# A change to a kernel

A Trainium2 kernel in raw Bass. Each change is traced through the code before it is run; then its result is given, and at the end why.

## The inputs

The reference program's inputs, by name, type and shape:

~~~text
x: float32 [1250, 768]
src: int32 [21250]
dst: int32 [21250]
edge_type_8: int32 [21250]
L0_gnn_W1: float32 [8, 768, 768]
L0_gnn_root1: float32 [768, 768]
L0_gnn_b1: float32 [768]
L0_gnn_W2: float32 [8, 768, 768]
L0_gnn_root2: float32 [768, 768]
L0_gnn_b2: float32 [768]
~~~

## The kernel

This version passes the check below. Parts that the changes do not touch are left out, as marked.

~~~python
import math
from contextlib import ExitStack
import concourse.bass as bass
from concourse import mybir
def rgcn_residual_layernorm(nc, x, src, dst, etype, w_all, b1, b2, out):
    f32, f32r, bf16, i32 = mybir.dt.float32, mybir.dt.float32r, mybir.dt.bfloat16, mybir.dt.int32
    ALU, ACT, AX = mybir.AluOpType, mybir.ActivationFunctionType, mybir.AxisListType
    N, D = x.shape
    E = src.shape[0]
    Q = w_all.shape[0]
    R = Q // 2 - 1
    P = 128
    K = D // P
    HALF = D // 2
    T = -(-N // P)
    ROWS = [min(P, N - t * P) for t in range(T)]
    LOG_P = P.bit_length() - 1
    EP = max(p for p in range(1, P + 1) if E % p == 0)
    EJ = E // EP
    NB = R * T
    SEG = 2 * T
    def bucket_tiles(t):
        mean = ROWS[t] * E / N / R
        return math.ceil((mean + 3 * math.sqrt(mean)) / P)
    BT = bucket_tiles(0)
    BT_LAST = bucket_tiles(T - 1)
    assert all(bucket_tiles(t) == BT for t in range(T - 1)) and BT_LAST <= BT
    RT = BT * (T - 1) + BT_LAST
    MAIN = R * RT
    SPILL = -(-E // P)
    COLS = MAIN + SPILL
    FIRST = [BT * t for t in range(T)]
    END = FIRST[1:] + [RT]
    SLOT = [i % BT for i in range(RT)]
    NSPLIT = BT
    NRAW = 6
    RAW_USES = [len(range(s, RT, NRAW)) for s in range(NRAW)]
    IDX_CUT = (RT + 1) // 2
    STEPS = 2 * T
    BANKS = 4
    CJ = 10
    CHUNKS = EJ // CJ
    ROOT1 = R // 2
    MEAN1 = R
    ROOT2 = R + 1
    MEAN2 = Q - 1
    NEAR = 5
    EPS = 1e-5
    assert T % 2 == 0 and STEPS % BANKS == 0 and EJ % CJ == 0 and CHUNKS <= STEPS and R == 8 and T == 10
    ctx = ExitStack()
    with ctx:
        def sb(name, shape, dt=f32):
            return ctx.enter_context(nc.sbuf_tensor(name, shape, dt))
        def sem(name):
            return ctx.enter_context(nc.semaphore(name))
        y = nc.dram_tensor("y", (R * N, D), f32).ap()
        table = nc.dram_tensor("edge_table", (P * COLS, 2), i32).ap()
# ... lines 58 to 75 left out
        before = sb("before", [P, P], bf16)
# ... lines 77 to 94 left out
        def at(name, shape, dt, offset):
            return nc.alloc_sbuf_tensor_at(name, shape, dt, offset=base + offset * 4)
        A0, G0, X0 = 0, T * D, (T + NRAW + 2 * NSPLIT) * D
        acc = at("acc", [P, T, D], f32, A0)
        raw = at("raw", [P, NRAW, D], f32, G0)
        g_high = at("g_high", [P, NSPLIT, D], f32r, G0 + NRAW * D)
        g_low = at("g_low", [P, NSPLIT, D], f32r, G0 + (NRAW + NSPLIT) * D)
        x_rows = at("x_rows", [P, 2, D], f32, X0)
        is_key = at("is_key", [EP, NB, EJ], bf16, G0)
        assert NB * EJ * 2 <= (NRAW + 2 * NSPLIT) * D * 4
        ranks = at("ranks", [EP, SEG, EJ], f32, A0)
        go_on = at("go_on", [EP, SEG, EJ], bf16, A0 + SEG * EJ)
        EF = A0 + -(-SEG * EJ * 3 // 16) * 8
        edge_f = at("edge_f", [EP, 12, EJ], f32, EF)
        assert EF + 12 * EJ <= T * D
        dst_hot = at("dst_hot", [EP, 2, CJ, P], bf16, X0)
        assert 2 * CJ * P * 2 <= 2 * D * 4
        prod = ctx.enter_context(nc.psum_tensor("prod", [P, BANKS, 512], f32))
        agg = ctx.enter_context(nc.psum_tensor("agg", [P, 2, 2, 512], f32))
        consts_set = sem("consts_set")
        keys_loaded = sem("keys_loaded")
        x_copied = sem("x_copied")
        relu_done = sem("relu_done")
        h_stored = sem("h_stored")
        x_loaded = [sem(f"x_loaded{s}") for s in range(2)]
        bias_loaded = sem("bias_loaded")
        table_cleared = sem("table_cleared")
        dve_step = sem("dve_step")
        pool_step = sem("pool_step")
        rows_counted = sem("rows_counted")
        rows_summed = sem("rows_summed")
        flags_counted = sem("flags_counted")
        flags_summed = sem("flags_summed")
        positions_ready = sem("positions_ready")
        scattered = sem("scattered")
        table_loaded = sem("table_loaded")
        index_loaded = sem("index_loaded")
        hot_ready = sem("hot_ready")
        chunk_counted = sem("chunk_counted")
        transposed = sem("transposed")
        h_high_ready = sem("h_high_ready")
        h_low_ready = sem("h_low_ready")
        w_loaded = sem("w_loaded")
        w_high_ready = sem("w_high_ready")
        w_low_ready = sem("w_low_ready")
        prod_done = sem("prod_done")
        y_staged = sem("y_staged")
        y_stored = [sem(f"y_stored{s}") for s in range(BANKS)]
        root_kept = sem("root_kept")
        raw_loaded = [sem(f"raw_loaded{s}") for s in range(NRAW)]
        high_ready = sem("high_ready")
        low_ready = sem("low_ready")
        one_hot_ready = sem("one_hot_ready")
        tile_used = sem("tile_used")
        bucket_added = sem("bucket_added")
        residual_loaded = [sem(f"residual_loaded{s}") for s in range(2)]
        x_biased = sem("x_biased")
        residual_added = sem("residual_added")
        var_ready = sem("var_ready")
        std_ready = sem("std_ready")
        normed = sem("normed")
        out_stored = sem("out_stored")
        spill_copied = [sem(f"spill_copied{l}") for l in range(2)]
        spill_shifted = [sem(f"spill_shifted{l}") for l in range(2)]
        spill_loaded = [sem(f"spill_loaded{l}") for l in range(2)]
        spill_high = [sem(f"spill_high{l}") for l in range(2)]
        spill_low = [sem(f"spill_low{l}") for l in range(2)]
        spill_hot = [sem(f"spill_hot{l}") for l in range(2)]
        spill_summed = [sem(f"spill_summed{l}") for l in range(2)]
        spill_added = [sem(f"spill_added{l}") for l in range(2)]
        spill_averaged = [sem(f"spill_averaged{l}") for l in range(2)]
        spill_turned = [sem(f"spill_turned{l}") for l in range(2)]
        spill_turned_high = [sem(f"spill_turned_high{l}") for l in range(2)]
        spill_turned_low = [sem(f"spill_turned_low{l}") for l in range(2)]
        spill_multiplied = [sem(f"spill_multiplied{l}") for l in range(2)]
        def unit(q, h):
            return 2 * q + h
        def stored_before(layer, r):
            return layer * (R - 1) + r - 1
        def two_relations(g, r):
            return lambda s: [("sum", g + s // T, r + s // T, s % T)]
        def one_relation(g, r):
            return lambda s: [("sum", g, r, t) for t in range(T) if s == min(2 * t + 3, STEPS - 1)]
        def averaging(g, r, n):
            def actions(s):
                todo = [("sum", g, r, s - 2)] if 2 <= s < T + 2 else []
                for t in ((s - T - 1,) if s < STEPS - 1 else (T - 2, T - 1)):
                    if t >= 0:
                        todo.append(("average", g + 1, 0, t))
                    if t >= 1:
                        todo.append(("turn", n, None, t - 1))
                return todo
            return actions
        def completing(s):
            todo = [("turn", 1, None, T - 1)] if s == 0 else []
            todo.append(("sum", R - 2 + s // T, R - 2 + s // T, s % T))
            return todo + ([("turn", 2, None, s - T - 1)] if s > T else [])
        def last_turn(s):
            return [("turn", 2, None, T - 1)] if s == 0 else []
        def finishing(s):
            if s == 0:
                return [("turn", 3, None, T - 1)]
            return [("sum", 2 * R - 1, R - 1, s - 3)] if 3 <= s < T + 3 else []
        SPILL_STEP = (T - 1, 2)
        def banks(shift, turning=False):
            return lambda s: 2 + s % 2 if turning and s >= T else (s + shift) % BANKS
        block = ctx.enter_context(nc.Block())
        @block.sync
        def _(sp):
            def load_unit(q, h):
                u = unit(q, h)
                if not (isinstance(q, int) and u == 0):
                    sp.wait_ge(w_high_ready, u)
                    sp.wait_ge(w_low_ready, u)
                w = w_all[bass.ds(q, 1), :, h * HALF:(h + 1) * HALF].rearrange("o (k p) n -> p (o k) n", p=P)
                sp.dma_start(w_raw[:], w).then_inc(w_loaded, 16)
            def store_y(yc, r, s):
                h, t = divmod(s, T)
                sp.wait_ge(y_staged, STEPS * yc + s + 1)
                sp.dma_start(y[bass.ds(r * N + t * P, ROWS[t]), h * HALF:(h + 1) * HALF],
                             y_stage[0:ROWS[t], s % BANKS, :]).then_inc(y_stored[s % BANKS], 16)
            def relation(q, yc, r):
                for s in range(STEPS):
                    store_y(yc, r, s)
                    if s == 4:
                        load_unit(q + 1, 0)
                    if s == 14:
                        load_unit(q + 1, 1)
            for n, a in enumerate((dst, etype, src)):
                sp.dma_start(edge_i[:, n, :], a.rearrange("(p j) -> p j", p=EP)).then_inc(keys_loaded, 16)
            load_unit(0, 0)
            for t in range(T):
                if t >= 2:
                    sp.wait_ge(transposed, 2 * (t - 1))
                sp.dma_start(x_rows[0:ROWS[t], t % 2, :],
                             x[t * P:t * P + ROWS[t], :]).then_inc(x_loaded[t % 2], 16)
            load_unit(0, 1)
            for n, b in enumerate((b1, b2)):
                sp.dma_start(bias[:, n, :], b.rearrange("(o n) -> o n", o=1).to_broadcast([P, D]))\
                    .then_inc(bias_loaded, 16)
            sp.wait_ge(consts_set, 1)
            sp.dma_start(table.rearrange("(p c) w -> p (c w)", p=P),
                         edges[:].rearrange("p c w -> p (c w)")).then_inc(table_cleared, 16)
            sp.dma_start(y[0:N, :], x).then_inc(x_copied, 16)
            with sp.Fori(0, ROOT1) as q:
                relation(q, q, q + 1)
            load_unit(ROOT1 + 1, 0)
            sp.wait_ge(scattered, 16 * EJ)
            sp.dma_start(edges[:].rearrange("p c w -> p (c w)"),
                         table.rearrange("(p c) w -> p (c w)", p=P)).then_inc(table_loaded, 16)
            load_unit(ROOT1 + 1, 1)
            with sp.Fori(ROOT1 + 1, R) as q:
                relation(q, q - 1, q)
            load_unit(ROOT2, 0)
            load_unit(ROOT2, 1)
            for t in range(T):
                sp.wait_ge(relu_done, t + 1)
                sp.dma_start(y[t * P:t * P + ROWS[t], :], acc[0:ROWS[t], t, :]).then_inc(h_stored, 16)
            load_unit(ROOT2 + 1, 0)
            load_unit(ROOT2 + 1, 1)
            sp.wait_ge(transposed, 4 * T)
            for t in range(T):
                if t >= 2:
                    sp.wait_ge(residual_added, t - 1)
                sp.dma_start(x_rows[0:ROWS[t], t % 2, :],
                             x[t * P:t * P + ROWS[t], :]).then_inc(residual_loaded[t % 2], 16)
                for s in (2 * t, 2 * t + 1):
                    store_y(R - 1, 1, s)
                    if s == 4:
                        load_unit(ROOT2 + 2, 0)
                    if s == 14:
                        load_unit(ROOT2 + 2, 1)
            with sp.Fori(2, R) as r:
                relation(r + ROOT2, stored_before(1, r), r)
            for t in range(T):
                sp.wait_ge(normed, t + 1)
                sp.dma_start(out[t * P:t * P + ROWS[t], :], acc[0:ROWS[t], t, :]).then_inc(out_stored, 16)
            sp.wait_ge(out_stored, 16 * T)
        @block.gpsimd
        def _(pool):
            steps = [0]
            def link(ins):
                steps[0] += 1
                ins.then_inc(pool_step, 1)
                pool.wait_ge(pool_step, steps[0])
# ... lines 280 to 294 left out
            def low_of_unit(q, h):
                u = unit(q, h)
                pool.wait_ge(w_high_ready, u + 1)
                pool.tensor_tensor(w_low[:, h], w_raw[:], w_high[:, h].bitcast(f32), ALU.subtract)\
                    .then_inc(w_low_ready, 1)
            def wait_both(semaphore, value):
                value = value if isinstance(value, int) else pool.snap(pool.to_reg(value))
                pool.wait_ge(table_loaded, 16)
                pool.wait_ge(semaphore, value)
            def load_index(part, r, count):
                buf, first = ((index_a, 0), (index_b, IDX_CUT))[part]
                n = buf.shape[1]
                pool.tensor_copy(buf[:], edges[:, bass.ds(r * RT + first, n), 0]).then_inc(index_loaded, 1)
                wait_both(index_loaded, count)
            def wait_y(layer, r):
                for s in range(BANKS):
                    pool.wait_ge(y_stored[s], 16 * (STEPS // BANKS) * (stored_before(layer, r) + 1))
            def gather(g, r, i, written, following):
# ... lines 313 to 315 left out
                if i == NRAW + 1:
                    load_index(1, r, 2 * g + 2)
                if i == IDX_CUT + NRAW + 1 and following is not None:
                    load_index(0, following, 2 * g + 3)
                col = index_a[:, i:i + 1] if i < IDX_CUT else index_b[:, i - IDX_CUT:i - IDX_CUT + 1]
                pool.indirect_dma_start(raw[:, slot, :], None, y[0:written * N, :],
                                        bass.IndirectOffsetOnAxis(ap=col, axis=0),
                                        bounds_check=row_limit, oob_is_err=False)\
                    .then_inc(raw_loaded[slot], 16)
            def gather_relation(g, r, following, written=R):
                for i in range(RT):
                    gather(g, r, i, written, following)
            def gather_spilled(layer, g):
                pool.wait_ge(low_ready, NRAW + RT * g)
                n = pool.value_load(spill_n[0:1, 0:1], min_val=0, max_val=SPILL)
                with pool.If(n > 0):
                    wait_y(layer, R - 1)
                    with pool.Fori(0, n) as i:
                        pool.wait_ge(spill_added[layer], NB * i + 1)
                        pool.tensor_copy(spill_index[:], edges[:, bass.ds(i + MAIN, 1), 0])\
                            .then_inc(spill_copied[layer], 1)
                        wait_both(spill_copied[layer], i + 1)
                        pool.indirect_dma_start(raw[:, 0, :], None, y,
                                                bass.IndirectOffsetOnAxis(ap=spill_index[:], axis=0),
                                                bounds_check=row_limit, oob_is_err=False)\
                            .then_inc(spill_loaded[layer], 16)
                    pool.wait_ge(spill_added[layer], NB * n + 1)
                pool.end_ifs()
            for u in range(NEAR):
                low_of_unit(u // 2, u % 2)
            pool.wait_ge(table_cleared, 16)
            pool.wait_ge(positions_ready, 1)
            for j in range(EJ):
                pool.indirect_dma_start(table, bass.IndirectOffsetOnAxis(ap=position[:, j:j + 1], axis=0),
                                        payload[:, j, :], None).then_inc(scattered, 16)
            pool.wait_ge(scattered, 16 * EJ)
            pool.wait_ge(chunk_counted, CHUNKS)
            link(pool.memset(raw[:], 0.0))
            pool.wait_ge(table_loaded, 16)
            load_index(0, 1, 1)
            pool.wait_ge(x_copied, 16)
            wait_y(0, ROOT1)
            with pool.Fori(0, ROOT1) as g:
                gather_relation(g, g + 1, g + 2, ROOT1 + 1)
            wait_y(0, ROOT1 + 1)
            gather_relation(R - 4, R - 3, 0, R - 2)
            gather_relation(R - 3, 0, R - 2, R - 2)
            wait_y(0, R - 2)
            gather_relation(R - 2, R - 2, R - 1, R - 1)
            gather_spilled(0, R - 1)
            wait_y(0, R - 1)
            gather_relation(R - 1, R - 1, 1)
            for t in range(T):
                pool.wait_ge(residual_loaded[t % 2], 16 * (t // 2 + 1))
                pool.wait_ge(bias_loaded, 32)
                pool.tensor_tensor(x_rows[:, t % 2, :], x_rows[:, t % 2, :], bias[:, 1, :], ALU.add)\
                    .then_inc(x_biased, 1)
            with pool.Fori(1, R - 2) as r:
                wait_y(1, r)
                gather_relation(r + R - 1, r, r + 1)
            wait_y(1, R - 2)
            gather_relation(2 * R - 3, R - 2, 0)
            pool.wait_ge(h_stored, 16 * T)
            gather_relation(2 * R - 2, 0, R - 1)
            gather_spilled(1, 2 * R - 1)
            wait_y(1, R - 1)
            gather_relation(2 * R - 1, R - 1, None)
        @block.scalar
        def _(act):
            def high_of_unit(q, h):
                u = unit(q, h)
                act.wait_ge(w_loaded, 16 * (u + 1))
                if not (isinstance(q, int) and q == 0):
                    act.wait_ge(prod_done, T * (u - 1))
                act.activation(w_high[:, h], w_raw[:], ACT.Copy).then_inc(w_high_ready, 1)
            def high_of_tile(g, i):
                slot = i % NRAW
                act.wait_ge(raw_loaded[slot], 16 * (RAW_USES[slot] * g + i // NRAW + 1))
                prev = i - NSPLIT if i >= NSPLIT else max(range(SLOT[i], RT, NSPLIT)) - RT
                act.wait_ge(tile_used, NSPLIT + RT * g + prev + 1)
                act.activation(g_high[:, SLOT[i], :], raw[:, slot, :], ACT.Copy).then_inc(high_ready, 1)
            def bucket(g, t):
                for i in range(FIRST[t], END[t]):
                    high_of_tile(g, i)
            def high_of_turn(n, t):
                for hh in range(2):
                    u = 2 * T * n + 2 * t + hh
                    act.wait_ge(transposed, u + 1)
                    bank = hh if n else u % BANKS
                    act.activation(h_high[:, 3 * hh:3 * hh + 3, t * P:(t + 1) * P],
                                   prod[:, bank, 0:HALF].rearrange("p (k n) -> p k n", n=P), ACT.Copy)\
                        .then_inc(h_high_ready, 1)
            def relu(t):
                act.wait_ge(bucket_added, 2 + T * (R - 1) + t + 1)
                act.wait_ge(root_kept, STEPS + T + t + 1)
                act.activation(acc[:, t, :], acc[:, t, :], ACT.Relu).then_inc(relu_done, 1)
            def stage_y(yc, k, s, bank):
                act.wait_ge(prod_done, k + 1)
                if not (isinstance(yc, int) and yc == 0 and s < BANKS):
                    act.wait_ge(y_stored[s % BANKS], 16 * ((STEPS // BANKS) * yc + s // BANKS))
                act.activation(y_stage[:, s % BANKS, :], prod[:, bank, 0:HALF], ACT.Copy)\
                    .then_inc(y_staged, 1)
            def matrix(q, yc, bank, actions=lambda s: [], more=True, spilled=None):
                for s in range(STEPS):
                    todo = actions(s)
                    sums = [a for a in todo if a[0] != "turn"]
                    for n, (what, a, _, t) in enumerate(sums[:1] + [("stage", 0, 0, 0)] + [a for a in todo if a not in sums[:1]]):
                        if what == "stage":
                            if yc is not None:
                                stage_y(yc, STEPS * q + s, s, bank(s))
                        elif what == "turn":
                            if a == 2:
                                relu(t)
                            high_of_turn(a, t)
                        else:
                            bucket(a, t)
                    if s == 1:
                        high_of_unit(q, 1)
                    if s == 11 and more:
                        high_of_unit(q + 1, 0)
                    if spilled and s == SPILL_STEP[spilled[0]]:
                        high_spilled(*spilled)
            def high_spilled(layer, g):
                act.wait_ge(positions_ready, 1)
                act.wait_ge(tile_used, NSPLIT + RT * g)
                n = act.value_load(spill_n[0:1, 0:1], min_val=0, max_val=SPILL)
                with act.If(n > 0):
                    with act.Fori(0, n) as i:
                        act.wait_ge(spill_loaded[layer], i * 16 + 16)
                        act.activation(g_high[:, 0, :], raw[:, 0, :], ACT.Copy).then_inc(spill_high[layer], 1)
                        for t in range(T):
                            act.wait_ge(spill_turned[layer], i * T + t + 1)
                            act.activation(g_high[:, 1, :].rearrange("p (c n) -> p c n", c=2),
                                           prod[:, 0:2, 0:HALF], ACT.Copy).then_inc(spill_turned_high[layer], 1)
                act.end_ifs()
            high_of_unit(0, 0)
            for t in range(T):
                high_of_turn(0, t)
            matrix(0, 0, banks(0))
            with act.Fori(1, ROOT1) as q:
                matrix(q, q, banks(0))
            high_of_unit(ROOT1, 1)
            high_of_unit(ROOT1 + 1, 0)
            with act.Fori(ROOT1 + 1, R - 1) as q:
                matrix(q, q - 1, banks(0), two_relations(2 * q - 2 * ROOT1 - 2, 0))
            matrix(R - 1, R - 2, banks(0, True), averaging(R - 4, None, 1))
            matrix(MEAN1, None, None, completing, spilled=(0, R - 1))
            matrix(ROOT2, None, None, last_turn)
            matrix(ROOT2 + 1, R - 1, banks(2))
            with act.Fori(2, R - 1) as r:
                matrix(r + ROOT2, stored_before(1, r), banks(2), one_relation(r + R - 2, None))
            matrix(MEAN2 - 1, 2 * R - 3, banks(2, True), averaging(2 * R - 3, None, 3))
            matrix(MEAN2, None, None, finishing, more=False, spilled=(1, 2 * R - 1))
            for t in range(T):
                act.wait_ge(var_ready, t + 1)
                act.activation(std[:, t % 2, 0:1], moments[:, t % 2, 1:2], ACT.Sqrt, bias=eps[:])\
                    .then_inc(std_ready, 1)
        @block.tensor
        def _(pe):
            def transpose_half(read, u, bank):
                for k in range(3):
                    c = 3 * (u % 2) + k
                    mm = pe.transpose(prod[:, bank, k * P:(k + 1) * P], read[:, c * P:(c + 1) * P], identity[:])
                mm.then_inc(transposed, 1)
            def product(q, h, t, bank):
                n = K * 3
                for k in range(K):
                    for left, right in ((h_high, w_high), (h_high, w_low), (h_low, w_high)):
                        n -= 1
                        mm = pe.matmul(prod[:, bank, 0:HALF], left[:, k, t * P:(t + 1) * P], right[:, h, k, :],
                                       start=(k == 0 and left is h_high and right is w_high), stop=(n == 0))
                return mm
            def unit_ready(q, h):
                pe.wait_ge(w_high_ready, unit(q, h) + 1)
                pe.wait_ge(w_low_ready, unit(q, h) + 1)
            def step(q, s, bank, free):
                h, t = divmod(s, T)
                if t == 0:
                    unit_ready(q, h)
                for wait in free:
                    pe.wait_ge(*wait)
                product(q, h, t, bank).then_inc(prod_done, 1)
            def bucket(g, t):
                par = t % 2
                pe.wait_ge(bucket_added, T * g + t + 1)
                pe.wait_ge(one_hot_ready, T * g + t + 1)
                last = END[t] - 1
                for i in range(FIRST[t], END[t]):
                    pe.wait_ge(low_ready, NRAW + RT * g + i + 1)
                    for part in (g_high, g_low):
                        for c in range(2):
                            mm = pe.matmul(agg[:, par, c, 0:HALF], one_hot[:, par, i - FIRST[t], :],
                                           part[:, SLOT[i], c * HALF:(c + 1) * HALF],
                                           start=(i == FIRST[t] and part is g_high),
                                           stop=(i == last and part is g_low), skip_group_check=True)
                    mm.then_inc(tile_used, 1)
            def sum_rows():
                pe.wait_ge(rows_counted, 1)
                pe.matmul(agg[:, 1, 0, 0:NB], before[0:EP, :], small_bf[0:EP, 1, :], start=True, stop=True)\
                    .then_inc(rows_summed, 1)
            def sum_flags():
                pe.wait_ge(flags_counted, 1)
                pe.matmul(agg[:, 1, 0, 0:1], before[0:EP, :], small_bf[0:EP, 2, 0:1], start=True, stop=True)
                pe.matmul(agg[:, 1, 1, 0:1], ones[0:EP, :], small_bf[0:EP, 2, 0:1], start=True, stop=True)\
                    .then_inc(flags_summed, 1)
            def sum_spilled(layer, g):
                kept_steps = STEPS * (1 + 2 * layer) + SPILL_STEP[layer] + 1
                q = (MEAN1, MEAN2)[layer]
                pe.wait_ge(positions_ready, 1)
                pe.wait_ge(bucket_added, 2 + T * g)
                n = pe.value_load(spill_n[0:1, 0:1], min_val=0, max_val=SPILL)
                def sum_bucket(i, key):
                    pe.wait_ge(spill_low[layer], i + 1)
                    pe.wait_ge(spill_hot[layer], i * NB + key + 1)
                    for part in (g_high, g_low):
                        for c in range(2):
                            mm = pe.matmul(agg[:, 0, c, 0:HALF], one_hot[:, 0, 0, :],
                                           part[:, 0, c * HALF:(c + 1) * HALF],
                                           start=part is g_high, stop=part is g_low, skip_group_check=True)
                    mm.then_inc(spill_summed[layer], 1)
                with pe.If(n > 0):
                    pe.wait_ge(root_kept, kept_steps)
                    pe.wait_ge(h_low_ready, 2 * T * (2 + 2 * layer))
                    unit_ready(q, 1)
                    with pe.Fori(0, n) as i:
                        for t in range(T):
                            sum_bucket(i, t)
                            pe.wait_ge(spill_averaged[layer], i * T + t + 1)
                            for c in range(K):
                                mm = pe.transpose(prod[:, c // 3, c % 3 * P:(c % 3 + 1) * P],
                                                  x_rows[:, 0, c * P:(c + 1) * P], identity[:])
                            mm.then_inc(spill_turned[layer], 1)
                            pe.wait_ge(spill_turned_low[layer], i * T + t + 1)
                            for h in range(2):
                                for k in range(K):
                                    cut = slice(k * P, (k + 1) * P)
                                    for left, right in ((g_high, w_high), (g_high, w_low), (g_low, w_high)):
                                        mm = pe.matmul(prod[:, 2 + h, 0:HALF], left[:, 1, cut], right[:, h, k, :],
                                                       start=(k == 0 and left is g_high and right is w_high),
                                                       stop=(k == K - 1 and left is g_low))
                            mm.then_inc(spill_multiplied[layer], 1)
                        with pe.Fori(1, R) as r:
                            for t in range(T):
                                sum_bucket(i, r * T + t)
                pe.end_ifs()
            def turn(n, t):
                if n == 2:
                    pe.wait_ge(relu_done, t + 1)
# ... lines 564 to 567 left out
                for hh in range(2):
                    u = 2 * T * n + 2 * t + hh
                    if t:
                        pe.wait_ge(h_low_ready, u - 1)
                    elif n == 2:
                        pe.wait_ge(root_kept, STEPS + T)
                    else:
                        pe.wait_ge(y_staged, STEPS * (R - 2 if n == 1 else 2 * R - 3) + T)
                    transpose_half(rows, u, hh)
            def staged(yc, turning=False):
                def free(s):
                    if isinstance(yc, int) and yc == 0 and s < BANKS:
                        return []
                    return [(y_staged, STEPS * yc + s + 1 - (2 if turning and s >= T else BANKS))]
                return free
            def kept(base, before, n=None, turning=False):
                def free(s):
                    wait = [(h_low_ready, 2 * T * n + 2 * s + 2)] if n is not None and s < T else []
                    if s < 2 and n is not None:
                        return wait + [(before[0], before[1] - 1 + s)]
                    if s < BANKS:
                        return wait + [(h_low_ready, 2 * T * (n + 1))]
                    return wait + [(root_kept, base + s + 1 - (2 if turning and s >= T else BANKS))]
                return free
            def matrix(q, bank, free, actions=lambda s: [], spilled=None, middle=None):
                for s in range(STEPS):
                    if s == T and middle:
                        middle()
                    step(q, s, bank(s), free(s))
                    for what, a, _, t in actions(s):
                        if what == "turn":
                            turn(a, t)
                        else:
                            bucket(a, t)
                    if spilled and s == SPILL_STEP[spilled[0]]:
                        sum_spilled(*spilled)
            pe.wait_ge(pool_step, 3)
            pe.wait_ge(consts_set, 1)
# ... lines 606 to 613 left out
            pe.wait_ge(h_low_ready, 2 * T)
            matrix(0, banks(0), staged(0), middle=sum_rows)
            matrix(1, banks(0), staged(1), middle=sum_flags)
            with pe.Fori(2, ROOT1) as q:
                matrix(q, banks(0), staged(q))
            for s in range(STEPS):
                step(ROOT1, s, s % BANKS, [(y_staged, STEPS * ROOT1 - BANKS + s + 1) if s < BANKS
# ... lines 621 to 629 left out
            with pe.Fori(ROOT1 + 1, R - 1) as q:
                matrix(q, banks(0), staged(q - 1), two_relations(2 * q - 2 * ROOT1 - 2, 0))
            matrix(R - 1, banks(0, True), staged(R - 2, True), averaging(R - 4, None, 1))
            matrix(MEAN1, banks(2, True), kept(STEPS, (y_staged, STEPS * (R - 1)), 1, True), completing,
                   spilled=(0, R - 1))
            matrix(ROOT2, banks(2), kept(2 * STEPS, (root_kept, 2 * STEPS), 2), last_turn)
            matrix(ROOT2 + 1, banks(2), lambda s: [(root_kept, 3 * STEPS - BANKS + s + 1)] if s < BANKS
                   else staged(R - 1)(s))
            with pe.Fori(2, R - 1) as r:
                matrix(r + ROOT2, banks(2), staged(stored_before(1, r)), one_relation(r + R - 2, None))
            matrix(MEAN2 - 1, banks(2, True), staged(2 * R - 3, True), averaging(2 * R - 3, None, 3))
            matrix(MEAN2, banks(2), kept(3 * STEPS, (y_staged, 2 * STEPS * (R - 1)), 3), finishing,
                   spilled=(1, 2 * R - 1))
        @block.vector
        def _(dve):
            steps = [0]
            def link(ins):
                steps[0] += 1
                ins.then_inc(dve_step, 1)
                dve.wait_ge(dve_step, steps[0])
            def low_of_unit(u, h=None):
                dve.wait_ge(w_high_ready, u + 1)
                if isinstance(u, int) and u == NEAR:
                    dve.wait_ge(w_low_ready, u)
                h = h if h is not None else u % 2
                dve.tensor_tensor(w_low[:, h], w_raw[:], w_high[:, h].bitcast(f32), ALU.subtract)\
                    .then_inc(w_low_ready, 1)
            def low_of_half(u, t, bank):
                k = 3 * (u % 2)
                psum = prod[:, bank, 0:HALF].rearrange("p (k n) -> p k n", n=P)
                high = h_high[:, k:k + 3, t * P:(t + 1) * P].bitcast(f32)
                low = h_low[:, k:k + 3, t * P:(t + 1) * P]
                dve.wait_ge(h_high_ready, u + 1)
                dve.tensor_tensor(low, psum, high, ALU.subtract).then_inc(h_low_ready, 1)
            def keep(k, t, h, bank, plus):
                dve.wait_ge(prod_done, k + 1)
                a = acc[:, t, h * HALF:(h + 1) * HALF]
                if plus is None:
                    ins = dve.tensor_copy(a, prod[:, bank, 0:HALF])
                else:
                    b = a if plus == "acc" else bias[:, 0, h * HALF:(h + 1) * HALF]
                    ins = dve.tensor_tensor(a, prod[:, bank, 0:HALF], b, ALU.add)
                ins.then_inc(root_kept, 1)
            def prepare(g, r, t):
                par = t % 2
                dve.wait_ge(tile_used, NSPLIT + RT * g + (END[t - 2] if t >= 2 else END[T - 2 + t] - RT))
                for i in range(FIRST[t], END[t]):
                    ins = dve.tensor_scalar(one_hot[:, par, i - FIRST[t], :], column[:],
                                            dst_flat[:, bass.ds(r * BT * T + i, 1)], None, ALU.is_equal)
                ins.then_inc(one_hot_ready, 1)
                for i in range(FIRST[t], END[t]):
                    dve.wait_ge(high_ready, RT * g + i + 1)
                    dve.tensor_tensor(g_low[:, SLOT[i], :], raw[:, i % NRAW, :],
                                      g_high[:, SLOT[i], :].bitcast(f32), ALU.subtract).then_inc(low_ready, 1)
            def add(g, r, t):
                dve.wait_ge(tile_used, NSPLIT + RT * g + END[t])
                a = acc[:, t, :].rearrange("p (c n) -> p c n", c=2)
                dve.scalar_tensor_tensor(a, agg[:, t % 2, :, 0:HALF], inv_count[:, bass.ds(r * T + t, 1)], a,
                                         ALU.mult, ALU.add).then_inc(bucket_added, 1)
            def average(g, t):
                n = 1 if g < R else 3
                dve.wait_ge(tile_used, NSPLIT + RT * g + END[t])
                if t >= 2:
                    dve.wait_ge(transposed, 2 * T * n + 2 * (t - 1))
                dve.tensor_scalar(x_rows[:, t % 2, :].rearrange("p (c n) -> p c n", c=2),
                                  agg[:, t % 2, :, 0:HALF], inv_count[:, t:t + 1], None, ALU.mult)\
                    .then_inc(bucket_added, 1)
            def added(g, t):
                dve.wait_ge(bucket_added, 2 + T * g + t + 1)
            def low_of_turn(n, t):
                for hh in range(2):
                    u = 2 * T * n + 2 * t + hh
                    low_of_half(u, t, hh if n else u % BANKS)
            def matrix(q, actions, keep_step=None, more=True, spilled=None, after=None):
                cut = SPILL_STEP[spilled[0]] if spilled else -1
                order = [(s, a[1:]) for s in range(STEPS) for a in actions(s) if a[0] != "turn"]
                ready = n = 0
                for s in range(STEPS):
                    if keep_step:
                        keep_step(s)
                    for what, *a in actions(s):
                        if what == "turn":
                            low_of_turn(a[0], a[2])
                            continue
                        ahead = n + 1 < len(order) and not (s <= cut < order[n + 1][0])
                        for m in range(ready, n + 1 + ahead):
                            prepare(*order[m][1])
                        ready = n + 1 + ahead
                        n += 1
                        if what == "average":
                            average(a[0], a[2])
                        else:
                            if keep_step:
                                dve.wait_ge(root_kept, STEPS * (1 if q == MEAN1 else 3) + (s if q == MEAN1 else a[2]) + 1)
                            add(*a)
                    if s == 2:
                        low_of_unit(unit(q, 1), 1)
                    if s == 12 and more:
                        low_of_unit(unit(q + 1, 0), 0)
                    if s == cut:
                        add_spilled(*spilled)
                    if after:
                        after(s)
            def add_spilled(layer, g):
# ... lines 734 to 737 left out
                def shift_and_sum(i, key):
                    dve.wait_ge(spill_shifted[layer], i * (NB + 1) + key + 1)
                    dve.tensor_scalar(one_hot[:, 0, 0, :], column[:], spill_gid[:], None,
                                      ALU.is_equal).then_inc(spill_hot[layer], 1)
                    dve.wait_ge(spill_hot[layer], i * NB + key + 1)
                    dve.tensor_scalar(spill_gid[:], spill_gid[:], float(-P), None, ALU.add)\
                        .then_inc(spill_shifted[layer], 1)
                    dve.wait_ge(spill_summed[layer], i * NB + key + 1)
                with dve.If(n > 0):
                    dve.wait_ge(root_kept, STEPS * (1 + 2 * layer) + SPILL_STEP[layer] + 1)
                    dve.wait_ge(transposed, 2 * T * (2 + 2 * layer))
                    with dve.Fori(0, n) as i:
# ... lines 750 to 784 left out
            F = [edge_f[:, n, :] for n in range(12)]
            TILE, DL, TYPE, SRC, KEY, ROW, GID, MPOS, CAP, FLAG, RANK, SPOS = F
            INT = [edge_i[:, n, :] for n in range(4)]
# ... lines 788 to 872 left out
            with dve.Fori(ROOT1 + 1, R - 1) as q:
                matrix(q, two_relations(2 * q - 2 * ROOT1 - 2, 2 * q - 2 * ROOT1 - 1))
            matrix(R - 1, averaging(R - 4, R - 3, 1))
            def keep_mean1(s):
                dve.wait_ge(bucket_added, 2 + T * (R - 2) + (s - T + 1 if s >= T else 0))
                keep(STEPS * MEAN1 + s, s % T, s // T, banks(2, True)(s), plus="acc")
            matrix(MEAN1, completing, keep_mean1, spilled=(0, R - 1))
            for s in range(STEPS):
                if s == 0:
                    low_of_turn(2, T - 1)
                    dve.wait_ge(transposed, 6 * T)
                    dve.wait_ge(h_stored, 16 * T)
                keep(STEPS * ROOT2 + s, s % T, s // T, banks(2)(s), plus=None)
                if s == 2:
                    low_of_unit(unit(ROOT2, 1))
# ... lines 888 to 899 left out
            with dve.Fori(2, R - 1) as r:
                matrix(r + ROOT2, one_relation(r + R - 2, r - 1))
            matrix(MEAN2 - 1, averaging(2 * R - 3, R - 2, 3))
            def norm(t):
                dve.wait_ge(std_ready, t + 1)
                link(dve.reciprocal(std[:, t % 2, 1:2], std[:, t % 2, 0:1]))
                dve.tensor_scalar(acc[:, t, :], acc[:, t, :], moments[:, t % 2, 0:1], std[:, t % 2, 1:2],
                                  ALU.subtract, ALU.mult).then_inc(normed, 1)
            def keep_mean2(s):
                dve.wait_ge(bucket_added, 2 + T * (2 * R - 1) + (s - T + 1 if s >= T else 0))
                keep(STEPS * MEAN2 + s, s % T, s // T, banks(2)(s), plus="acc")
            def layer_norm(s):
                t = s - T
                if t >= 0:
                    dve.wait_ge(root_kept, 3 * STEPS + s + 1)
                    dve.bn_stats(stats[:, t % 2, 0, :], acc[:, t, 0:HALF])
                    link(dve.bn_stats(stats[:, t % 2, 1, :], acc[:, t, HALF:D]))
                    dve.bn_aggr(moments[:, t % 2, :], stats[:, t % 2].rearrange("p c s -> p (c s)"))\
                        .then_inc(var_ready, 1)
                if t >= 1:
                    norm(t - 1)
            matrix(MEAN2, finishing, keep_mean2, more=False, spilled=(1, 2 * R - 1), after=layer_norm)
            norm(T - 1)
def kernel(x, src, dst, edge_type_8, L0_gnn_W1, L0_gnn_root1, L0_gnn_b1, L0_gnn_W2, L0_gnn_root2, L0_gnn_b2):
# ... lines 924 to 931 left out
    arrays = {f"in_{k}": np.ascontiguousarray(v) for k, v in arrays.items()}
    nc = bacc.Bacc("TRN2", target_bir_lowering=False, num_devices=1)
    args = [nc.dram_tensor(k, v.shape, mybir.dt.from_np(v.dtype), kind="ExternalInput").ap()
            for k, v in arrays.items()]
    out = nc.dram_tensor("out", x.shape, mybir.dt.float32, kind="ExternalOutput").ap()
    rgcn_residual_layernorm(nc, *args, out)
    r = run_bass_kernel_spmd(nc, [arrays], core_ids=[0])
    return r.results[0]["out"]
~~~

## The check

Each version is built for the chip and then run in the instruction-level simulator with its race detector on. The run must end, and the outputs must be finite and agree with the reference within bounds. A version can fail by a data race, a semaphore race, a deadlock, NaN or inf, wrong values, a read of memory that it has not written, or a refusal by the build. The simulator fills memory that was never written with NaN and refuses most reads of bytes that still belong to an earlier tile. The race detector takes semaphore waits and drains, with what follows from them, as order. Queue order serves between TensorE's matmuls and transposes, except in the row-tile case below; on another engine it does not order a compute instruction's write after an earlier compute instruction's read, whatever the distance. It also counts as data races, when nothing orders them, two engines on one PSUM bank and 32-partition quadrant, reads included; two matmuls from different row tiles of one tiling mode into one bank and quadrant; and two Pool instructions in which different Q7 cores both read or both write the same 16 partitions, the cores being counted from each operand's start partition. A wait on an engine's compute instruction covers its earlier compute instructions. Most reads of SBUF or PSUM bytes last written under another tensor's name are refused, padding included.

## Change 1, to the kernel above

~~~diff
--- before.py
+++ after.py
@@ -177,12 +177,11 @@
             return lambda s: [("sum", g, r, t) for t in range(T) if s == min(2 * t + 3, STEPS - 1)]
         def averaging(g, r, n):
             def actions(s):
-                todo = [("sum", g, r, s - 2)] if 2 <= s < T + 2 else []
-                for t in ((s - T - 1,) if s < STEPS - 1 else (T - 2, T - 1)):
-                    if t >= 0:
-                        todo.append(("average", g + 1, 0, t))
-                    if t >= 1:
-                        todo.append(("turn", n, None, t - 1))
+                todo = [("sum", g, r, t) for t in range(T) if s == 2 + (4 * t + 3) // 5]
+                if s >= T:
+                    todo.append(("average", g + 1, 0, s - T))
+                if s > T:
+                    todo.append(("turn", n, None, s - T - 1))
                 return todo
             return actions
         def completing(s):
@@ -415,25 +414,36 @@
                     act.wait_ge(y_stored[s % BANKS], 16 * ((STEPS // BANKS) * yc + s // BANKS))
                 act.activation(y_stage[:, s % BANKS, :], prod[:, bank, 0:HALF], ACT.Copy)\
                     .then_inc(y_staged, 1)
-            def matrix(q, yc, bank, actions=lambda s: [], more=True, spilled=None):
+            def matrix(q, yc, bank, actions=lambda s: [], more=True, spilled=None, ahead=False):
+                cut = SPILL_STEP[spilled[0]] if spilled else -1
+                order = [(s, a) for s in range(STEPS) for a in actions(s) if a[0] != "turn"]
+                ready = n = 0
                 for s in range(STEPS):
-                    todo = actions(s)
-                    sums = [a for a in todo if a[0] != "turn"]
-                    for n, (what, a, _, t) in enumerate(sums[:1] + [("stage", 0, 0, 0)] + [a for a in todo if a not in sums[:1]]):
-                        if what == "stage":
-                            if yc is not None:
-                                stage_y(yc, STEPS * q + s, s, bank(s))
-                        elif what == "turn":
-                            if a == 2:
-                                relu(t)
-                            high_of_turn(a, t)
-                        else:
-                            bucket(a, t)
+                    sums = sum(a[0] != "turn" for a in actions(s))
+                    turns = [a for a in actions(s) if a[0] == "turn"]
+                    n += sums
+                    if not ahead:
+                        for m in range(ready, n):
+                            bucket(order[m][1][1], order[m][1][3])
+                        ready = n
+                    if yc is not None:
+                        stage_y(yc, STEPS * q + s, s, bank(s))
+                    for _, turn, _, t in turns:
+                        if turn == 2:
+                            relu(t)
+                    if ahead and sums:
+                        last = min(n + 1, len(order))
+                        last -= last > n and s <= cut < order[n][0]
+                        for m in range(ready, last):
+                            bucket(order[m][1][1], order[m][1][3])
+                        ready = last
+                    for _, turn, _, t in turns:
+                        high_of_turn(turn, t)
                     if s == 1:
                         high_of_unit(q, 1)
                     if s == 11 and more:
                         high_of_unit(q + 1, 0)
-                    if spilled and s == SPILL_STEP[spilled[0]]:
+                    if s == cut:
                         high_spilled(*spilled)
             def high_spilled(layer, g):
                 act.wait_ge(positions_ready, 1)
@@ -458,13 +468,13 @@
             high_of_unit(ROOT1 + 1, 0)
             with act.Fori(ROOT1 + 1, R - 1) as q:
                 matrix(q, q - 1, banks(0), two_relations(2 * q - 2 * ROOT1 - 2, 0))
-            matrix(R - 1, R - 2, banks(0, True), averaging(R - 4, None, 1))
-            matrix(MEAN1, None, None, completing, spilled=(0, R - 1))
+            matrix(R - 1, R - 2, banks(0, True), averaging(R - 4, None, 1), ahead=True)
+            matrix(MEAN1, None, None, completing, spilled=(0, R - 1), ahead=True)
             matrix(ROOT2, None, None, last_turn)
             matrix(ROOT2 + 1, R - 1, banks(2))
             with act.Fori(2, R - 1) as r:
                 matrix(r + ROOT2, stored_before(1, r), banks(2), one_relation(r + R - 2, None))
-            matrix(MEAN2 - 1, 2 * R - 3, banks(2, True), averaging(2 * R - 3, None, 3))
+            matrix(MEAN2 - 1, 2 * R - 3, banks(2, True), averaging(2 * R - 3, None, 3), ahead=True)
             matrix(MEAN2, None, None, finishing, more=False, spilled=(1, 2 * R - 1))
             for t in range(T):
                 act.wait_ge(var_ready, t + 1)
~~~

### Trace

1. The hunks in order.
- `averaging`: the sums move to steps `2 + (4 * t + 3) // 5`, the averages to `s - T`, the turns to `s - T - 1`. All three compute engines read it (ACT, PE, DVE). It touches `agg`, `x_rows`, prod banks 0/1, `h_high`, `h_low`, and `bucket_added`, `tile_used`, `transposed`.
- ACT `matrix`: a new `ahead` mode converts the tiles of one bucket more, after `stage_y` and before `high_of_turn`. It touches `g_high`, `high_ready`, `h_high_ready`, `relu_done`.
- ACT calls: `ahead=True` for `R - 1`, `MEAN1` and `MEAN2 - 1`. PE and DVE `matrix` are not altered.

2. New schedule with T = 10, STEPS = 20. Sums t = 0..9 fall at s = 2, 3, 4, 5, 5, 6, 7, 8, 9, 9. Averages t = 0..9 fall at s = 10..19. Turns t = 0..8 fall at s = 11..19. Turn 9 is left to `completing(0)` (or `finishing(0)`), as before. The total is 10 sums, 10 averages and 9 turns, so no count of `bucket_added` or `transposed` changes.

3. Does an earlier turn overwrite `h_high` still in use? Turn t writes columns of tile t, which the product at step 10 + t reads last. PE issues the turn's transposes at step 11 + t, after that product. ACT waits `transposed >= u + 1`, and the check lets a wait on an engine's compute instruction cover its earlier compute instructions. DVE's `h_low` write follows through `h_high_ready`. This closes.

4. Do turns collide with products in PSUM? `banks(0, True)` gives s % 4 below step 10 and 2 or 3 from there. Turn 0 at step 11 uses banks 0 and 1, last written at steps 8 and 9. It waits `y_staged >= 20 * 6 + 10 = 130`, so steps 0..9 of that matrix have been copied out. From step 10 the product wait is `s + 1 - 2`, so step 12 on bank 2 waits for step 10's staging. This closes.

5. `x_rows` and `agg`: `average` for t >= 2 waits `transposed >= 2*T*n + 2*(t-1)`, which covers turn t - 2, now issued at step t + 9, one step ahead of the average at t + 10. PE `bucket` waits `bucket_added >= T*g + t + 1`, which with the offset of 2 means the bucket two earlier has been added. Both are count-based and survive the denser schedule.

6. Matrix R - 1 in `ahead` mode, first trip. At s = 2, n = 1 and last = 2, so ACT converts buckets 0 and 1 of g = 4. Bucket 1's tile i waits `tile_used >= NSPLIT + RT*4 + (i - NSPLIT) + 1`, that is bucket 0's tile at PE. PE does bucket 0 in step 2, needing `low_ready`. DVE's `prepare` of bucket 0 comes first in its step 2, before anything that needs bucket 1's high. This closes.

7. Middle trip, s = 5, with two sums. ACT has converted 0..3 and now does 4 and 5; bucket 5 waits for PE's bucket 4 in the same step. DVE prepares 4, adds 3, then prepares 5 and adds 4. PE's bucket 4 waits for the add of bucket 2 only. No cycle.

8. Trip with a turn, s = 11. ACT converts average bucket t = 2, then does `high_of_turn(1, 0)`. Bucket 2 waits for PE's bucket t = 1, which precedes the turn in PE's step 11. DVE prepared t = 1 at s = 10, and at s = 11 it prepares t = 2 and averages t = 1 before `low_of_turn(1, 0)`. Here all three engines put the bucket before the turn, so ACT's order agrees. Last trip, s = 19: n = 20, last = min(21, 20) = 20, so nothing is left ahead.

9. MEAN1, s = 0. Here `completing(0)` lists the turn first: `("turn", 1, None, T - 1)`, then `("sum", 6, 6, 0)`. Is ACT's order still compatible? ACT: sums = 1, n = 1, last = min(2, 20) = 2. The cut test reads `s <= cut < order[n][0]`, i.e. 0 <= 9 < 1, false, so last stays 2. ACT runs bucket (6, 0), then bucket (6, 1), and only then `high_of_turn(1, 9)`.

10. Bucket (6, 0) waits on `tile_used` of tiles of g = 5, all used by the end of matrix R - 1, so it can finish. Bucket (6, 1), first tile i = BT: prev = 0, so ACT waits `tile_used >= NSPLIT + RT*6 + 1`. That value needs PE's first tile of bucket (6, 0).

11. PE at step 0 issues the product, then turn 9. For u = 38 and 39 its waits on `h_low_ready` are 37 and 38, met by turn 8 (20 + 18 = 38), so ACT's turn 9 is not needed there. Part of `turn` is left out; at best it lets PE pass. PE then reaches bucket (6, 0) and waits `low_ready >= NRAW + RT*6 + 1`, which only DVE's `prepare(6, 6, 0)` supplies.

12. Could DVE have prepared (6, 0) earlier? In DVE `matrix`, `ready = n = 0` and `order` are local to each call, and matrix R - 1's order ends with average t = 9 of g = 5. So `prepare(6, 6, 0)` belongs to MEAN1's step 0. There DVE runs `keep_step(0)`, then walks `actions(0)`: the turn is first, and `low_of_turn(a[0], a[2])` runs before the `continue`. `low_of_half` for u = 38 waits `h_high_ready >= 39`.

13. `h_high_ready` reaches 39 only with ACT's `high_of_turn(1, 9)`, which stands behind bucket (6, 1). Thus ACT waits for PE's `tile_used`, PE for DVE's `low_ready`, DVE for ACT's `h_high_ready`. No other instruction that can still run increments these counts: the spill branch uses its own semaphores. The cycle is independent of data and timing. The version before converted only bucket (6, 0) ahead of the turn, and that one needs nothing from PE's MEAN1 work.

14. The remaining places. In MEAN1's later steps with a("turn", 2), the sum comes first in the list and `relu(t)` has been put before the look-ahead; these steps are never reached. At s = cut = 9 the order guard gives 9 <= 9 < 10, so the look-ahead stops before the spill work, which reuses `g_high` slot 0. MEAN2 keeps `ahead=False`, and its turn 9 at step 0 has no sum beside it in `finishing(0)`, so it does not form this cycle.

15. Weighing: the reordered schedule of `averaging` holds on banks, `h_high` and `x_rows` by the counts in steps 3 to 8. The first and certain failure is MEAN1's step 0, where the look-ahead bucket stands in front of a turn that DVE performs before preparing the current bucket. The forecast is that the run stops there with ACT, PE and DVE waiting on each other.

Verdict before the run: it deadlocks (chance of passing: 3 in 100).

### Result

The version deadlocked.

~~~text
DeadlockException: Deadlock detected!
simulate(): machine quiescent with 18 timeline(s) still parked — deadlock:
  core 0 I-15102: parked on SemWait { wait: SyncWait { sync_type: semaphore, id: 122, ant_name: Some("h_high_ready"), wait_mode: sem_ge_imm, wait_value: Some(39), wait_reg: None }, receive_overhead_ns: 7 }
  core 0 I-1868: parked on SemWait { wait: SyncWait { sync_type: semaphore, id: 141, ant_name: Some("low_ready"), wait_mode: sem_ge_imm, wait_value: Some(181), wait_reg: None }, receive_overhead_ns: 8 }
  core 0 I-3799: parked on SemWait { wait: SyncWait { sync_type: semaphore, id: 143, ant_name: Some("tile_used"), wait_mode: sem_ge_imm, wait_value: Some(178), wait_reg: None }, receive_overhead_ns: 8 }
[cut]
~~~

## Trying a fix

Step 13 found this cycle. With `NRAW` 6, `NSPLIT` 3 and RT 29, the second line's `low_ready` 181 is 6 + 174 + 1, PE's bucket (6, 0); the third's `tile_used` 178 is 3 + 174 + 1, ACT's bucket (6, 1); the first's `h_high_ready` 39 is DVE's turn 9.

~~~diff
--- before.py
+++ after.py
@@ -434,5 +434,5 @@
                     if ahead and sums:
                         last = min(n + 1, len(order))
-                        last -= last > n and s <= cut < order[n][0]
+                        last -= last > n and (actions(s)[0][0] == "turn" or s <= cut < order[n][0])
                         for m in range(ready, last):
                             bucket(order[m][1][1], order[m][1][3])
~~~

At MEAN1's step 0, ACT now converts only bucket (6, 0) before turn 9, so DVE can pass the turn and prepare that bucket. ACT's step 1 supplies bucket (6, 1), which DVE's step 0 awaits, and (6, 2). No count or space changes, and the other sum steps list a sum first. The risk is a second fault hidden in MEAN1 or in the denser `averaging`; the `relu` and spill orders appear sound. Chance of passing: 88 in 100.

The patched version passed the check.

The run confirms that converting bucket (6, 1) after turn 9 breaks the cycle; it was not run on a chip. The patch cures it and gives up one bucket of look-ahead, at `MEAN1`'s step 0 only. The cause's "`low_ready` 181 is 6 + 174 + 1, PE's bucket (6, 0)" is false as a reading of the line: PE's `bucket` stops earlier, at `one_hot_ready` 61. The line is likely Pool's, at a wait in left-out lines of `gather`.

## Why change 1 failed

Each engine runs its stream in order, and DVE's `matrix` walks `actions(s)` in list order, so the head of `completing(0)` decides what DVE can prepare. A look-ahead bucket needs the current one consumed, so it may not stand before a turn that DVE takes first. Before the change, ACT converted only the current bucket there.

A chip would hang too (not run): the Trainium skill's page "Debugging Trainium Hangs" lists unsatisfiable semaphore waits as a cause.

The trace in hindsight. The forecast was right, by the real cause. Steps 9, 10 and 12 decided it, step 12 above all: DVE's turn precedes `prepare(6, 6, 0)`. Steps 11 and 13 miss one point: PE's first unmet wait in `bucket` is `one_hot_ready` T*6 + 0 + 1 = 61, which stands before `low_ready`. The same `prepare` supplies both, so the cycle stands. The recount of sums at 2, 3, 4, 5, 5, 6, 7, 8, 9, 9, of `y_staged` 130 and of `h_low_ready` 38 agrees. Step 11 touched the left-out lines of `turn` but only allowed that PE passes them; the lines of the message that are printed do not show PE's wait. The patched version keeps the new `averaging` and the spill guard, which supports steps 3 to 8 and 14 under the simulator.

To carry over. When one engine is made to convert a bucket ahead of a turn, compare the order of sum and turn on all engines in every action list that uses the look-ahead, including the special first step. A look-ahead that needs the current bucket consumed cannot stand before a turn that another engine performs before preparing the current bucket.
